# A change to a kernel

A Trainium2 kernel in raw Bass. Each change is traced through the code before it is run; then its result is given, and at the end why.

## The inputs

The reference program's inputs, by name, type and shape:

~~~text
x: float32 [1250, 512]
src: int32 [41250]
dst: int32 [41250]
edge_attr_512: float32 [41250, 512]
L0_gnn_virt_h: float32 [1, 512]
L0_gnn_virt_edge_index: int32 [2, 1]
L0_gnn_Wq: float32 [512, 512]
L0_gnn_Wk: float32 [512, 512]
L0_gnn_Wv: float32 [512, 512]
L0_gnn_bn_gamma: float32 [512]
L0_gnn_bn_beta: float32 [512]
L0_mix_w_qkv: float32 [512, 1536]
L0_mix_w_out: float32 [512, 512]
L0_mix_b_out: float32 [512]
L0_ffn_gate_w: float32 [8, 512]
L0_ffn_w1: float32 [8, 512, 128]
L0_ffn_b1: float32 [8, 128]
L0_ffn_w2: float32 [8, 128, 512]
L0_ffn_b2: float32 [8, 512]
L0_ffn_sw1: float32 [512, 512]
L0_ffn_sb1: float32 [512]
L0_ffn_sw2: float32 [512, 512]
L0_ffn_sb2: float32 [512]
L1_gnn_Wm: float32 [512, 512]
L1_gnn_bm: float32 [512]
L1_gnn_Wu: float32 [512, 1024]
L1_gnn_bu: float32 [512]
L1_gnn_gamma: float32 [512]
L1_gnn_beta: float32 [512]
L1_mix_qkv_w: float32 [1536, 512]
L1_mix_qkv_b: float32 [1536]
L1_mix_out_w: float32 [512, 512]
L1_mix_out_b: float32 [512]
L1_mix_ln_gamma: float32 [512]
L1_mix_ln_beta: float32 [512]
L1_ffn_attn_w: float32 [512, 1]
L1_ffn_attn_b: float32 [1]
L1_ffn_gate_w: float32 [512, 8]
L1_ffn_gate_b: float32 [8]
L1_ffn_w1: float32 [8, 512, 256]
L1_ffn_b1: float32 [8, 256]
L1_ffn_w2: float32 [8, 256, 512]
L1_ffn_b2: float32 [8, 512]
~~~

## The kernel

This version passes the check below. Parts that the changes do not touch are left out, as marked.

~~~python
import concourse.bass as bass
from concourse import mybir
from contextlib import ExitStack
import numpy as np
F32 = mybir.dt.float32
F32R = mybir.dt.float32r
BF16 = mybir.dt.bfloat16
FP16 = mybir.dt.float16
I32 = mybir.dt.int32
U32 = mybir.dt.uint32
U16 = mybir.dt.uint16
ALU = mybir.AluOpType
ACT = mybir.ActivationFunctionType
AX = mybir.AxisListType
ds = bass.ds
N = 1250
D = 512
# ... lines 18 to 20 left out
P = 125
NT = N // P
# ... lines 23 to 30 left out
EPS = 1e-5
class Kernel:
    def __init__(self, nc, ctx):
        self.nc, self.ctx = nc, ctx
        self.banks = ctx.enter_context(nc.psum_tensor("banks", [128, 8, 512], F32))
        self.sems = []
    def sem(self, name):
        self.sems.append(self.nc.alloc_semaphore(name=name))
        return self.sems[-1]
    def clear(self):
        self.nc.clear_and_free_semaphores(self.sems)
        self.nc.all_engine_barrier()
# ... lines 43 to 49 stand in the diff
        def sb(name, shape, dt):
            return ctx.enter_context(nc.sbuf_tensor(name, shape, dt))
# ... lines 52 to 67 left out
        oh_s = sb("oh_s", [128, GC, 3 * SW], BF16)
        oh_d = sb("oh_d", [128, GC, P + 1], F32R)
# ... lines 70 to 75 stand in the diff
        s_all = k.sem("s_all")
        s_tab = k.sem("s_tab")
# ... lines 78 to 80 left out
        s_oh = [k.sem(f"s_oh{c}") for c in range(GC)]
        s_use = [k.sem(f"s_use{c}") for c in range(GC)]
# ... lines 83 to 88 stand in the diff
        banks = k.banks
        block = ctx.enter_context(nc.Block())
        edge_h = edge_attr.rearrange("(c p) f -> c p f", p=EC)
        def visits(eng, t):
            v0 = eng.value_load(tab[0:1, 0, ds(t, 1)], min_val=0, max_val=NT * G)
            v1 = eng.value_load(tab[0:1, 1, ds(t, 1)], min_val=1, max_val=NT * G)
            return v0, v1
        @block.sync
        def _(sp):
            sp.dma_start(idx_i[:, 0, :], src).then_inc(s_idx, 16)
            sp.dma_start(idx_i[:, 1, :], dst).then_inc(s_idx, 16)
            sp.wait_ge(s_tab, 1)
            with sp.Fori(0, NT) as t:
                v0, v1 = visits(sp, t)
                shift = sp.value_load(tab[0:1, 2, ds(t, 1)], min_val=0, max_val=2 * NT * G)
                with sp.Fori(v0, v1) as v:
                    g = sp.snap(nc.s_assert_within(v + shift - NT * G, 0, G - 1))
                    for c in range(GC):
# ... lines 107 to 112 stand in the diff
                      allow_small_or_imprecise_dtypes=True)
            pool.iota(iota_t[:, :, :], [[P, NT], [1, P + 1]], base=0, channel_multiplier=0,
                      allow_small_or_imprecise_dtypes=True)
            pool.iota(tcol[:, 0, :, :], [[P, NT], [0, G]], base=0, channel_multiplier=0,
                      allow_small_or_imprecise_dtypes=True)
            pool.iota(tcol[:, 1, :, :], [[P, NT], [0, G]], base=P, channel_multiplier=0,
                      allow_small_or_imprecise_dtypes=True)
            pool.iota(gnum[:, 0, :, :], [[0, NT], [1, G]], base=1, channel_multiplier=0,
# ... lines 121 to 130 left out
            with pool.Fori(0, NT) as t:
                v0, v1 = visits(pool, t)
                with pool.Fori(v0, v1) as v:
                    for c in POOL_LO:
                        pool.wait_ge(s_hi[c], v + 1)
                        pool.wait_ge(s_use[c], v + 1)
                        pool.tensor_tensor(e_lo[:, c, :], raw[:, c, :], e_hi[:, c, :].bitcast(F32),
# ... lines 138 to 144 stand in the diff
            with act.Fori(0, NT) as t:
                v0, v1 = visits(act, t)
                with act.Fori(v0, v1) as v:
                    for c in range(GC):
                        act.wait_ge(s_raw[c], v * 16 + 16)
                        act.wait_ge(s_use[c], v + 1)
                        act.copy(e_hi[:, c, :], raw[:, c, :]).then_inc(s_hi[c], 1)
                act.wait_ge(s_fin, t + 1)
# ... lines 153 to 168 stand in the diff
            dve.tensor_reduce(gext[:, 0, :], dg, AX.X, ALU.max).then_inc(s_prep, 1)
            dve.tensor_reduce(gext[:, 1, :], dg, AX.X, ALU.min, negate=True).then_inc(s_prep, 1)
# ... lines 171 to 173 left out
            def link(ins):
                step[0] += 1
                ins.then_inc(s_prep, 1)
                dve.wait_ge(s_prep, step[0])
# ... lines 178 to 197 left out
            link(dve.tensor_scalar(tab[:, 2, :], lo, float(NT * G), None, ALU.add))
# ... lines 199 to 205 stand in the diff
                shift = dve.value_load(tab[0:1, 2, ds(t, 1)], min_val=0, max_val=2 * NT * G)
                with dve.Fori(v0, v1) as v:
                    g = dve.snap(nc.s_assert_within(v + shift - NT * G, 0, G - 1))
                    for c in range(GC):
                        chunk = ds(g * GC + c, 1)
                        dve.wait_ge(s_use[c], v + 1)
                        dve.tensor_scalar(oh_s[:, c, :], iota_s[:, :], src_f[:, chunk], None, ALU.is_equal)
                        tile_nodes = iota_t[:, ds(t, 1), :].rearrange("p a f -> p (a f)")
# ... lines 214 to 216 left out
                        if c not in POOL_LO:
# ... lines 218 to 227 stand in the diff
                pe.sem_inc(s_use[c], 1)
            pe.sem_inc(s_tr, 1)
            pe.wait_ge(s_tab, 1)
            with pe.Fori(0, NT) as t:
                v0, v1 = visits(pe, t)
                pe.wait_ge(s_ct, t + 1)
                pe.wait_ge(s_es, t + 1)
# ... lines 235 to 250 left out
                pe.matmul(banks[:P, 3, :], zero_b[:, 0:P], zero_b[:, :], start=False, stop=True).then_inc(s_fin, 1)
                pe.wait_ge(s_ct, t + 2)
                pe.wait_ge(s_tre, t + 1)
# ... lines 254 to 257 left out
class Weights:
    def __init__(self, k, sb, name, pieces, stages=2):
        self.pieces, self.stages = [], stages
        for dram, hi, lo in pieces:
            rows = min(max(1, STAGE // hi.shape[-1]), hi.shape[1])
            self.pieces += [((dram, r, rows), hi[:, r:r + rows], lo[:, r:r + rows])
                            for r in range(0, hi.shape[1], rows)] if len(hi.shape) == 3 else [((dram, 0, 0), hi, lo)]
        self.stage = sb(f"{name}_stage", [128, stages, STAGE], F32)
        self.s_in = [k.sem(f"s_{name}_w_in{b}") for b in range(stages)]
        self.s_hi = k.sem(f"s_{name}_w_hi")
        self.s_lo = k.sem(f"s_{name}_w_lo")
    def view(self, n):
        hi = self.pieces[n][1]
        rows, size = hi.shape[0], hi.free_size()
        flat = self.stage[:rows, n % self.stages, 0:size]
        return flat if len(hi.shape) == 2 else flat.rearrange("p (a b) -> p a b", b=hi.shape[-1])
    def load(self, sp, *chosen, first=0, last=None):
        for n, ((dram, r, rows), _, _) in list(enumerate(self.pieces))[first:last]:
# ... lines 276 to 282 left out
    def high(self, act):
        for n, (_, hi, _) in enumerate(self.pieces):
            act.wait_ge(self.s_in[n % self.stages], 16 * (n // self.stages + 1))
            act.copy(hi, self.view(n)).then_inc(self.s_hi, 1)
    def low(self, dve):
        for n, (_, hi, lo) in enumerate(self.pieces):
# ... lines 289 to 291 left out
        for n, (_, hi, lo) in enumerate(self.pieces):
# ... lines 293 to 296 left out
    def wait(self, pe, pieces=None):
# ... lines 298 to 306 left out
class Normed:
    def __init__(self, k, sb, name, x, mean, rstd, ident, bank, affine=None):
        self.k, self.x, self.mean, self.rstd, self.ident, self.bank = k, x, mean, rstd, ident, bank
        self.affine = affine
        self.xn = sb(f"{name}_xn", [P, 2, D], F32)
        self.hi = sb(f"{name}_hi", [128, KT, 2, P], F32R)
        self.lo = sb(f"{name}_lo", [128, KT, 2, P], F32R)
        self.s_xn = k.sem(f"s_{name}_xn")
        self.s_aff = k.sem(f"s_{name}_aff")
        self.s_xt = k.sem(f"s_{name}_xt")
        self.s_hi = k.sem(f"s_{name}_hi")
        self.s_lo = k.sem(f"s_{name}_lo")
        self.s_used = k.sem(f"s_{name}_used")
# ... lines 320 to 345 left out
    def high(self, act, i):
        for h in range(2):
            act.wait_ge(self.s_xt, 2 * i + h + 1)
            act.wait_ge(self.s_used, i + 1)
            act.copy(self.hi[:, :, h, :], self.psum(h)).then_inc(self.s_hi, 1)
# ... lines 351 to 362 left out
def chain(eng, sem, start=0):
    n = [start]
    def link(ins):
        n[0] += 1
# ... lines 367 to 411 stand in the diff
    with ExitStack() as ctx:
        def sb(name, shape, dt):
            return ctx.enter_context(nc.sbuf_tensor(name, shape, dt))
# ... lines 415 to 417 left out
        with ExitStack() as inner:
            def sbi(name, shape, dt):
                return inner.enter_context(nc.sbuf_tensor(name, shape, dt))
# ... lines 421 to 437 left out
            def _(sp):
                w.load(sp)
                late.load(sp)
            @block.gpsimd
            def _(pool):
                pool.memset(vs[:, :, :, DH:DH + 1], 1.0).then_inc(s_one, 1)
                late.split(pool)
# ... lines 445 to 481 left out
            def _(dve):
                dve.sem_inc(s_kl, 2)
                xt.rows(dve, 0)
                w.low(dve)
                xt.low(dve, 0)
                with dve.Fori(0, NP) as i:
                    xt.rows(dve, i + 1)
                    for a in range(4):
                        dve.wait_ge(s_kh, 4 * i + a + 1)
                        for e, (r0, r1) in enumerate(rows):
                            q0, q1 = rows[1 - e]
                            ins = dve.tensor_tensor(kst[q0:q1, 2 * a + e, kcols(i)], banks[r0:r1, 2 + a % 2, 0:2 * P],
                                                    kst[r0:r1, 2 * a + e, kcols(i)].bitcast(F32), ALU.subtract)
                        ins.then_inc(s_kl, 1)
                    xt.low(dve, i + 1)
# ... lines 497 to 507 left out
        on = sb("on", [P, 2, D // 2], F32)
# ... lines 509 to 522 left out
        block = ctx.enter_context(nc.Block())
        rows = ((0, 64), (64, 128))
# ... lines 525 to 591 left out
        def _(act):
# ... lines 593 to 598 left out
            def out(i, h):
# ... lines 600 to 602 left out
                act.copy(so[:, h % 2, :], banks[:DH + 1, 2 + h % 2, 0:2 * P]).then_inc(s_so, 1)
# ... lines 604 to 623 left out
        def _(dve):
# ... lines 625 to 634 left out
            def divide(i, q):
# ... lines 636 to 641 left out
                dve.reciprocal(zr[:, 1], zr[:, 0]).then_inc(s_n, 1)
# ... lines 643 to 687 left out
def batchnorm_phase(k, x, y, ones_n, gamma, beta):
    nc, banks = k.nc, k.banks
    with ExitStack() as ctx:
        def sb(name, shape, dt):
            return ctx.enter_context(nc.sbuf_tensor(name, shape, dt))
# ... lines 693 to 704 left out
        block = ctx.enter_context(nc.Block())
        def tile(a, t):
            return a[:, ds(t, 1), :].rearrange("p a f -> p (a f)")
        @block.sync
        def _(sp):
            sp.dma_start(row[:, 0, :], gamma.partition_broadcast(P)).then_inc(s_row, 16)
            sp.dma_start(row[:, 1, :], beta.partition_broadcast(P)).then_inc(s_row, 16)
        @block.tensor
        def _(pe):
            for t in range(NT):
                ins = pe.matmul(banks[:P, 0, :], ones_n[:P, :P], y[:, t, :], start=t == 0, stop=t == NT - 1)
            ins.then_inc(s_m, 1)
            pe.sem_inc(s_u, 2)
            for t in range(NT):
                pe.wait_ge(s_s, t + 1)
                pe.matmul(banks[:P, 1, :], ones_n[:P, :P], sq[:, t % 2, :], start=t == 0,
                          stop=t == NT - 1).then_inc(s_u, 1)
        @block.scalar
        def _(act):
            with act.Fori(0, NP) as i:
                for h in range(2):
                    act.wait_ge(s_d, 2 * i + h + 1)
                    act.wait_ge(s_u, 2 * i + h + 1)
                    act.activation(sq[:, h, :], tile(y, 2 * i + h), ACT.Square).then_inc(s_s, 1)
            act.wait_ge(s_c, 1)
            act.activation(inv[:, 1, :], inv[:, 0, :], ACT.Sqrt).then_inc(s_v, 1)
# ... lines 731 to 750 left out
        def _(pool):
            with pool.Fori(0, NP) as i:
                for h in range(2):
                    pool.wait_ge(s_o, 4 * i + 3 + h)
                    pool.tensor_tensor(tile(y, 2 * i + h), tile(y, 2 * i + h), tile(x, 2 * i + h),
                                       ALU.add).then_inc(s_p, 1)
def mix_phase(k, name, x, y, mean, rstd, ident, mask, head_cols, head_rows, wqkv, qkv_b, q_cols, wout, out_b, affine=None, base=None):
    nc, banks = k.nc, k.banks
    with ExitStack() as ctx:
        def sb(nm, shape, dt):
            return ctx.enter_context(nc.sbuf_tensor(f"{name}_{nm}", shape, dt))
        def sem(nm):
            return k.sem(f"s_{name}_{nm}")
# ... lines 764 to 768 left out
        rows = sb("rows", [P, 5, D], F32)
# ... lines 770 to 772 left out
        with ExitStack() as inner:
            def sbi(nm, shape, dt):
                return inner.enter_context(nc.sbuf_tensor(nm, shape, dt))
            wk = [sbi(f"{name}_wk{a}", [128, KT, D], F32R) for a in range(2)]
            wv = [sbi(f"{name}_wv{a}", [128, KT, D], F32R) for a in range(2)]
            wo = [sbi(f"{name}_wo{a}", [128, KT, D], F32R) for a in range(2)]
            wsrc = wqkv.rearrange("(c p) f -> p c f", p=128)
            w = Weights(k, sbi, f"{name}k", [
                (wsrc[:, :, D:2 * D], wk[0][:], wk[1][:]), (wsrc[:, :, 2 * D:3 * D], wv[0][:], wv[1][:])], stages=3)
            late = Weights(k, sbi, f"{name}l", [
                (wout.rearrange("(c p) f -> p c f", p=128), wo[0][:], wo[1][:]),
# ... lines 784 to 789 stand in the diff
            ones = sbi(f"{name}_ones", [P, 2], F32)
            kvm = sbi(f"{name}_kvm", [128, KT, 128], F32)
            ksm = sbi(f"{name}_ksm", [128, KT], F32)
            ks8f = sbi(f"{name}_ks8f", [128, KT, H], F32)
            hcol = sbi(f"{name}_hcol", [128, KT, H], F32)
            hrow = sbi(f"{name}_hrow", [H, KT, 128], F32)
            kvt = [sbi(f"{name}_kvt{a}", [128, KT, 128], F32R) for a in range(2)]
# ... lines 797 to 804 left out
            def _(sp):
                sp.dma_start(rows[:, 2, :], out_b.partition_broadcast(P)).then_inc(s_row, 16)
                sp.dma_start(hcol[:, :, :], head_cols).then_inc(s_row, 16)
                sp.dma_start(hrow[:, :, :], head_rows).then_inc(s_row, 16)
                if affine:
                    sp.dma_start(rows[:, 3, :], affine[0].partition_broadcast(P)).then_inc(s_row, 16)
                    sp.dma_start(rows[:, 4, :], affine[1].partition_broadcast(P)).then_inc(s_row, 16)
                if bias:
                    sp.dma_start(rows[:, 0, :], qkv_b[D:2 * D].partition_broadcast(P)).then_inc(s_row, 16)
                    sp.dma_start(rows[:, 1, :], qkv_b[2 * D:3 * D].partition_broadcast(P)).then_inc(s_row, 16)
                    sp.dma_start(bq[:, :], q_cols).then_inc(s_row, 16)
                w.load(sp)
                late.load(sp)
            nrow = 48 + (32 if affine else 0) + (48 if bias else 0)
            @block.gpsimd
            def _(pool):
                pool.memset(ones[:, :], 1.0).then_inc(s_one, 1)
                late.split(pool)
            @block.tensor
            def _(pe):
# ... lines 825 to 851 left out
                for j in range(KT):
# ... lines 853 to 855 left out
                    ins = product(pe, banks[:, 2 + j, :], kvt, wo, lambda a, b, c: (a[:, c, :], b[:, c, :]), [j])
# ... lines 857 to 862 stand in the diff
                    for h in range(2):
                        if bias:
                            act.wait_ge(s_kb, 2 * i + h + 1)
                            src = kf[:, h, :]
                        else:
                            act.wait_ge(s_kp, 2 * i + h + 1)
                            src = banks[:P, 2 + h, :]
                        act.activation(kx[:, h, 0, :], src, ACT.Exp)
                        act.activation(kx[:, h, 1, :], src, ACT.Relu).then_inc(s_ke, 1)
                    for h in range(2):
                        act.wait_ge(s_kf, 2 * i + h + 1)
                        act.copy(kh[:, h, :], kf[:, h, :]).then_inc(s_kh, 1)
                    for h in range(2):
# ... lines 876 to 879 left out
                        act.copy(vh[:, h, :], vf[:, h, :] if bias else banks[:P, 4 + h, :]).then_inc(s_vh, 1)
                    xt.high(act, i + 1)
                act.wait_ge(s_f, 3)
                act.copy(kvt[0][:, :, :], kvm[:, :, :]).then_inc(s_f, 1)
                for j in range(KT):
                    act.wait_ge(s_w, j + 1)
# ... lines 886 to 891 stand in the diff
                w.low(dve)
                xt.low(dve, 0)
                with dve.Fori(0, NP) as i:
# ... lines 895 to 955 left out
        block = ctx.enter_context(nc.Block())
        def tile(a, t):
            return a[:, ds(t, 1), :].rearrange("p a f -> p (a f)")
# ... lines 959 to 999 left out
        def _(act):
            def elu(i):
# ... lines 1002 to 1006 left out
                for f in range(KT):
                    act.wait_ge(s_qf, KT * i + f + 1)
                    act.copy(qp[0][:, f, :], qf[:, f, :]).then_inc(s_qh, 1)
# ... lines 1010 to 1012 left out
            with act.Fori(0, NP) as i:
                act.wait_ge(s_zr, i + 1)
                act.copy(zs[0][:, :], rz[:, 1, :]).then_inc(s_zh, 1)
                act.wait_ge(s_qz, i + 2)
                act.wait_ge(s_o, 2 * i + 1)
                act.copy(qs[0][:, :, :, :].rearrange("p c h n -> p c (h n)"), qz[:, :, :]).then_inc(s_sh, 1)
# ... lines 1019 to 1021 left out
        def _(dve):
# ... lines 1023 to 1043 left out
            with dve.Fori(0, NP) as i:
# ... lines 1045 to 1047 left out
                dve.reciprocal(rz[:, 1, :], rz[:, 0, :]).then_inc(s_zr, 1)
# ... lines 1049 to 1071 left out
        def _(pool):
            pool.sem_inc(s_y, 2)
            with pool.Fori(0, NP) as i:
                for h in range(2):
                    t = 2 * i + h
                    if once is not None:
                        pool.wait_ge(s_b, t + 1)
                    pool.wait_ge(s_t, t + 3)
                    pool.tensor_tensor(tile(y, t), tile(y, t), tmp[:, h, :], ALU.add).then_inc(s_y, 1)
def eps_of(name):
    return {"mix0": 1e-6, "mix1": 1e-8}[name]
def flat(a, t):
    return a[:, ds(t, 1), :].rearrange("p a f -> p (a f)")
def plain(a, b, c):
    return a[:, c, :], b[:, c, :]
def experts_phase(k, x, mean, rstd, ident, sel, gate_w, w1, sw1, w2, sw2, b1_cols, b2_rows):
    nc, banks = k.nc, k.banks
    EX, FT = 8, 12
    with ExitStack() as ctx:
        def sb(nm, shape, dt):
            return ctx.enter_context(nc.sbuf_tensor(f"moe_{nm}", shape, dt))
        def sem(nm):
            return k.sem(f"s_moe_{nm}")
# ... lines 1095 to 1105 left out
            (w1.rearrange("(c p) f -> p c f", p=128), v1[0][:], v1[1][:])])
        late = Weights(k, sb, "moel", [
# ... lines 1108 to 1113 stand in the diff
        iota8 = sb("iota8", [P, EX], F32)
        g1 = sb("g1", [P, 8, 2, EX], F32)
# ... lines 1116 to 1123 left out
        s_ct = sem("ct")
# ... lines 1125 to 1132 left out
        block = ctx.enter_context(nc.Block())
# ... lines 1134 to 1136 left out
        def _(sp):
            sp.dma_start(b1[:, :], b1_cols).then_inc(s_bl, 16)
            sp.dma_start(hp[0:EX, :, :].rearrange("p a b -> p (a b)"), sel[:, 0:4 * P]).then_inc(s_bl, 16)
            sp.dma_start(hr[0:EX, :, :].rearrange("p a b -> p (a b)"), sel[:, 4 * P:8 * P]).then_inc(s_bl, 16)
            sp.dma_start(g1[0:EX, 0:2, :, :].rearrange("p a b c -> p (a b c)")[:, 0:EX * 128 - 8 * P],
                         sel[:, 8 * P:EX * 128]).then_inc(s_bl, 16)
            w.load(sp)
            late.load(sp)
        @block.gpsimd
        def _(pool):
            pool.iota(iota8[:, :], [[1, EX]], base=0, channel_multiplier=0,
                      allow_small_or_imprecise_dtypes=True).then_inc(s_c0, 1)
            late.split(pool)
        @block.tensor
        def _(pe):
# ... lines 1152 to 1156 left out
            with pe.Fori(0, NP) as i:
# ... lines 1158 to 1163 left out
                for q, f in enumerate(order):
                    if q == 3:
# ... lines 1166 to 1169 left out
                        ins.then_inc(s_ct, 1)
# ... lines 1171 to 1184 left out
                for h in range(2):
# ... lines 1186 to 1191 left out
                        ins = product(pe, out, ht, v2, half_of(h), [f], first=False, last=q == FT - 1)
# ... lines 1193 to 1198 stand in the diff
            with act.Fori(0, NP) as i:
                act.wait_ge(s_gs, LINKS * i + 2)
                act.activation(g1[:, 1], g1[:, 0], ACT.Exp).then_inc(s_ge, 1)
                for q in range(FT + 1):
# ... lines 1203 to 1208 left out
                    if q:
# ... lines 1210 to 1214 left out
                        act.copy(ht[0][:, f, :, :].rearrange("p h n -> p (h n)"),
                                 (hp if f < EX else hr)[:, m % 2, :]).then_inc(s_hh, 1)
                xt.high(act, i + 1)
        @block.vector
# ... lines 1219 to 1224 stand in the diff
            dve.tensor_copy(flat_sel[:, 4 * P:8 * P], hr[0:EX, :, :].rearrange("p a b -> p (a b)")).then_inc(s_c0, 1)
# ... lines 1226 to 1233 left out
            with dve.Fori(0, NP) as i:
                xt.rows(dve, i + 1)
                n = [0]
                def link(ins):
                    n[0] += 1
                    ins.then_inc(s_gs, 1)
                    dve.wait_ge(s_gs, LINKS * i + n[0])
# ... lines 1241 to 1266 left out
                dve.wait_ge(s_ct, i + 1)
# ... lines 1268 to 1290 left out
def graph_phase(k, x, y, mean, rstd, ident, deg, counts_d, esum_d, wm, wu, bias_rows, gamma, beta):
    nc, banks = k.nc, k.banks
    with ExitStack() as ctx:
        def sb(nm, shape, dt):
            return ctx.enter_context(nc.sbuf_tensor(f"gn_{nm}", shape, dt))
        def sem(nm):
            return k.sem(f"s_gn_{nm}")
# ... lines 1298 to 1316 left out
        stats = sb("stats", [P, NT, nc.vector.BN_STATS_DIM], F32)
        mv = sb("mv", [P, NT, 2], F32)
# ... lines 1319 to 1324 left out
        s_ag = sem("ag")
# ... lines 1326 to 1335 left out
        s_ln, s_sq, s_f1, s_f2 = sem("ln"), sem("sq"), sem("f1"), sem("f2")
        block = ctx.enter_context(nc.Block())
# ... lines 1338 to 1340 left out
        def _(sp):
            def load(n):
                t = tile_of(sp, n)
                sp.wait_ge(s_cl, n + 1)
                sp.dma_start(cin[:, :, :], counts_d[ds(t, 1), :, :, :].rearrange("t p a d -> (t p) a d")).then_inc(s_in[0], 16)
                sp.wait_ge(s_e1, n + 1)
                sp.dma_start(ein[:, :], esum_d[ds(t, 1), :, :].rearrange("t p f -> (t p) f")).then_inc(s_in[1], 16)
# ... lines 1348 to 1360 left out
            for landed in s_in:
                sp.wait_ge(landed, (NT + 3) * 16)
        @block.gpsimd
        def _(pool):
            late.split(pool)
            pool.wait_ge(s_row, 32)
            with pool.Fori(0, NT) as t:
                pool.tensor_tensor(flat(y, t), flat(y, t), row[:, 1, :], ALU.add).then_inc(s_yb, 1)
        @block.tensor
        def _(pe):
            def sums(n, h):
# ... lines 1372 to 1377 left out
                ins.then_inc(s_ag, 1)
            pe.sem_inc(xt.s_used, 1)
            pe.sem_inc(s_ag, 1)
# ... lines 1381 to 1388 left out
            with pe.Fori(0, NP) as i:
                pe.wait_ge(s_ge, 2 * i + 1)
                for h in range(2):
# ... lines 1392 to 1396 left out
                    pe.transpose(banks[0:2, 6 + h, 0:P], ag[:, h, D:D + 2], ident[:P, :P]).then_inc(s_at, 1)
# ... lines 1398 to 1423 left out
        def _(act):
            def counts_high(n):
                act.wait_ge(s_in[0], n * 16 + 16)
                act.wait_ge(s_ag, n + 1)
                act.copy(cs[0][:, :, :], cin[:, :, :]).then_inc(s_ch, 1)
            act.sem_inc(s_ge, 1)
            for t in range(NT):
                act.wait_ge(s_xf, t + 1)
                act.copy(xa[0][:, t, :], xf[:, t % 2, :]).then_inc(s_xh, 1)
# ... lines 1433 to 1437 left out
            with act.Fori(0, NP) as i:
                act.wait_ge(s_mp, KT * i + 1)
                act.wait_ge(s_u, 2 * i + 1)
                for h in range(2):
                    act.wait_ge(s_at, 2 * i + h + 3)
                    act.copy(at[0][:, :, h, :], banks[:, 4 + h, 0:KT * P].rearrange("p (c n) -> p c n", n=P))
                    act.copy(gt[:, h, :], banks[0:2, 6 + h, 0:P]).then_inc(s_ah, 1)
                counts_high(2 * i + 3)
                for f in range(KT):
                    act.wait_ge(s_mp, KT * i + f + 2)
                    act.copy(mt[0][:, f, :, :].rearrange("p h n -> p (h n)"), banks[:, 6 + f % 2, 0:2 * P]).then_inc(s_mh, 1)
# ... lines 1449 to 1455 left out
            act.activation(lr[:, 1, :], lr[:, 0, :], ACT.Sqrt).then_inc(s_sq, 1)
        @block.vector
        def _(dve):
# ... lines 1459 to 1462 left out
            def average(n, h):
                t = tile_of(dve, n)
                dve.wait_ge(s_in[1], n * 16 + 16)
                dve.wait_ge(s_ag, n + 2)
# ... lines 1467 to 1470 left out
                dve.tensor_scalar(ag[:, h, 0:D], ag[:, h, 0:D], rd[:, 1, ds(t, 1)], None, ALU.mult).then_inc(s_e2, 1)
# ... lines 1472 to 1500 left out
            with dve.Fori(0, NP) as i:
# ... lines 1502 to 1520 left out
                for h in range(2):
# ... lines 1522 to 1524 left out
                    dve.tensor_tensor(flat(x, t), xf[:, h, :], og[:, h, :], ALU.add).then_inc(s_go, 1)
                xt.low(dve, i + 1)
                for h in range(2):
                    t = 2 * i + h
                    dve.wait_ge(s_go, t + 3)
                    dve.bn_stats(flat(stats, t), flat(x, t)).then_inc(s_bs, 1)
            dve.wait_ge(s_bs, NT)
            for t in range(NT):
                dve.bn_aggr(mv[:, t, :], stats[:, t, :]).then_inc(s_bs, 1)
            dve.wait_ge(s_bs, 2 * NT)
            dve.tensor_scalar(lr[:, 0, :], mv[:, :, 1], EPS, None, ALU.add).then_inc(s_ln, 1)
            dve.wait_ge(s_sq, 1)
            dve.reciprocal(lr[:, 2, :], lr[:, 1, :]).then_inc(s_ln, 1)
# ... lines 1538 to 1550 left out
def pooled_phase(k, x, mean, rstd, ident, attn_w, attn_b, gate_w, gate_b, w1, b1_cols, w2, b2):
    nc, banks = k.nc, k.banks
    EX, HT, TOP = 8, 2, 2
    with ExitStack() as ctx:
        def sb(nm, shape, dt):
            return ctx.enter_context(nc.sbuf_tensor(f"po_{nm}", shape, dt))
        def sem(nm):
            return k.sem(f"s_po_{nm}")
# ... lines 1559 to 1561 left out
        with ExitStack() as inner:
            def sbi(nm, shape, dt):
                return inner.enter_context(nc.sbuf_tensor(f"po_{nm}", shape, dt))
# ... lines 1565 to 1569 left out
            xw = sbi("xw", [P, 2, D], F32)
            sc = sbi("sc", [P, 2, NT], F32)
            top = sbi("top", [128, 2], F32)
            glob = sbi("glob", [128, 1], F32)
            tot = sbi("tot", [128, 1], F32)
            pl = sbi("pl", [128, KT], F32)
            r1 = sbi("r1", [1, 8, EX], F32)
# ... lines 1577 to 1582 stand in the diff
            @block.sync
            def _(sp):
                sp.dma_start(aw[:, :], attn_w.partition_broadcast(P)).then_inc(s_in, 16)
                sp.dma_start(ab[:, :], attn_b.partition_broadcast(P)).then_inc(s_in, 16)
                sp.dma_start(gw[:, :, :], gate_w.rearrange("(c p) e -> p c e", p=128)).then_inc(s_in, 16)
                sp.dma_start(gb[:, :], gate_b.partition_broadcast(1)).then_inc(s_in, 16)
            @block.gpsimd
            def _(pool):
                pool.memset(ones[:, :], 1.0)
                pool.iota(iota8[:, :], [[1, EX]], base=0, channel_multiplier=0,
                          allow_small_or_imprecise_dtypes=True).then_inc(s_c, 1)
                pool.wait_ge(s_s, 4)
# ... lines 1595 to 1600 stand in the diff
                        dve.tensor_scalar(xa[:, t, :], x[:, t, :], mean[:, t:t + 1], rstd[:, t:t + 1], ALU.subtract,
                                          ALU.mult).then_inc(s_x, 1)
                    if t >= 2:
                        dve.wait_ge(s_m, t - 1)
                        dve.tensor_reduce(sc[:, 0, t - 2:t - 1], xw[:, t % 2, :], AX.X, ALU.add).then_inc(s_w, 1)
                    if 1 <= t <= NT:
                        dve.wait_ge(s_x, t)
# ... lines 1608 to 1643 left out
                link(dve.reciprocal(r0[:, 7:8], r0[:, 6:7]))
                link(dve.tensor_scalar(gn[:, :], r0[:, 3:5], r0[:, 7:8], None, ALU.mult))
                dve.sem_inc(s_gb, 1)
                dve.wait_ge(s_gb, 2)
# ... lines 1648 to 1653 stand in the diff
                act.activation(r1[:, 2], r1[:, 1], ACT.Exp).then_inc(s_ge, 1)
            @block.tensor
# ... lines 1656 to 1701 left out
        block = ctx.enter_context(nc.Block())
        @block.sync
        def _(sp):
            e = [sp.value_load(chosen[0:1, j:j + 1], min_val=0, max_val=EX - 1) for j in range(TOP)]
            for j in range(TOP):
                sp.dma_start(b1[:, j * HT:(j + 1) * HT], b1_cols[ds(e[j], 1)].rearrange("a p f -> (a p) f"))\
                  .then_inc(s_b1, 16)
            w.load(sp, e)
            late.load(sp, e)
        @block.gpsimd
        def _(pool):
            late.split(pool)
# ... lines 1714 to 1739 left out
        def _(act):
# ... lines 1741 to 1744 left out
            with act.Fori(0, NP) as i:
                for f in range(FT):
# ... lines 1747 to 1751 left out
                    act.copy(ht[0][:, f, :, :].rearrange("p h n -> p (h n)"), hf[:, f % 2, :]).then_inc(s_hh, 1)
# ... lines 1753 to 1781 left out
def graph_transformer(nc, x_in, src, dst, edge_attr, ident_in, mask_in, head_cols, head_rows, sel_in, mean_in,
# ... lines 1783 to 1787 left out
    counts_d = nc.dram_tensor("edge_counts", [NT, P, NT, P], U16).ap()
    esum_d = nc.dram_tensor("edge_sums", [NT, P, D], F32).ap()
    with ExitStack() as ctx:
        k = Kernel(nc, ctx)
        ident = k.keep("ident", [128, 128], F32)
        mask = k.keep("mask", [128, 128], F32)
        ones_n = k.keep("ones_n", [128, 128], F32)
        mean = k.keep("mean", [P, NT], F32)
        rstd = k.keep("rstd", [P, NT], F32)
# ... lines 1797 to 1808 stand in the diff
                        sp.dma_start(ident[:, :], ident_in).then_inc(s_const, 16)
# ... lines 1810 to 1849 stand in the diff
                @block.sync
                def _(sp):
                    for t in range(NT):
                        sp.dma_start(out[t * P:(t + 1) * P, :], y[:, t, :]).then_inc(s_out, 16)
                    sp.wait_ge(s_out, NT * 16)
# ... lines 1855 to 1904 left out
~~~

## The check

Each version is built for the chip and then run in the instruction-level simulator with its race detector on. The run must end, and the outputs must be finite and agree with the reference within bounds. A version can fail by a data race, a semaphore race, a deadlock, NaN or inf, wrong values, a read of memory that it has not written, or a refusal by the build. The simulator fills memory that was never written with NaN and refuses most reads of bytes that still belong to an earlier tile.

## Change 1, to the kernel above

~~~diff
--- before.py
+++ after.py
@@ -43,7 +43,7 @@
         self.sems = []
     def keep(self, name, shape, dt):
         return self.ctx.enter_context(self.nc.sbuf_tensor(name, shape, dt))
-def edge_phase(k, src, dst, edge_attr, counts, esum, deg, ident):
+def edge_phase(k, src, dst, edge_attr, counts, counts_d, esum_d, deg, ident, x_in, x, stats):
     nc = k.nc
     ctx = ExitStack()
     with ctx:
@@ -70,6 +70,7 @@
         oh_db = sb("oh_db", [128, GC, P + 1], BF16)
         zero_b = sb("zero_b", [128, D], BF16)
         ct = sb("ct", [128, 3 * SW], F32)
+        es = sb("es", [P, D], F32)
         s_idx = k.sem("s_idx")
         s_iota = k.sem("s_iota")
         s_prep = k.sem("s_prep")
@@ -83,6 +84,10 @@
         s_fin = k.sem("s_fin")
         s_ct = k.sem("s_ct")
         s_es = k.sem("s_es")
+        s_ste = k.sem("s_ste")
+        s_stc = k.sem("s_stc")
+        s_x = k.sem("s_x")
+        s_xu = k.sem("s_xu")
         s_deg = k.sem("s_deg")
         s_tr = k.sem("s_tr")
         s_tre = k.sem("s_tre")
@@ -107,6 +112,9 @@
                         sp.wait_ge(s_lo[c], v + 1)
                         sp.dma_start(raw[:, c, :], edge_h[ds(GC * g + c, 1), :, :].rearrange("a p f -> (a p) f"))\
                           .then_inc(s_raw[c], 16)
+            sp.wait_ge(s_stc, NT * 16)
+            sp.wait_ge(s_ste, NT * 16 + 16)
+            sp.wait_ge(s_x, NT * 16 + 16)
         @block.gpsimd
         def _(pool):
             pool.iota(iota_s[:, :], [[1, 3 * SW]], base=0, channel_multiplier=0,
@@ -138,7 +146,11 @@
                                            ALU.subtract).then_inc(s_lo[c], 1)
         @block.scalar
         def _(act):
-            act.sem_inc(s_deg, 1)
+            def rows_of(t):
+                act.dma_start(flat(x, t), x_in[ds(t * P, P), :]).then_inc(s_x, 16)
+            rows_of(0)
+            act.sem_inc(s_es, 1)
+            act.sem_inc(s_ste, 16)
             act.sem_inc(s_ct, 1)
             act.sem_inc(s_tre, 1)
             act.wait_ge(s_tab, 1)
@@ -153,16 +165,28 @@
                 act.wait_ge(s_tr, t + 1)
                 act.wait_ge(s_deg, t + 1)
                 act.copy(ct[:P, :].rearrange("p (b f) -> p b f", b=3), banks[:P, 0:3, 0:SW]).then_inc(s_ct, 1)
+                act.wait_ge(s_ste, t * 16 + 16)
+                act.copy(es[:, :], banks[:P, 3, :]).then_inc(s_es, 1)
                 act.wait_ge(s_tr, t + 2)
                 act.copy(counts[:, ds(t, 1), 0:8, :].rearrange("p t (b a) f -> p (t b) (a f)", b=2),
                                banks[:P, 4:6, 0:4 * P])
                 act.copy(counts[:, ds(t, 1), 8:NT, :].rearrange("p t a f -> p (t a f)"),
                                banks[:P, 6, 0:2 * P]).then_inc(s_tre, 1)
+                act.wait_ge(s_xu, t + 1)
+                rows_of(act.snap(nc.s_assert_within((t + 1) % NT, 0, NT - 1)))
+                act.wait_ge(s_es, t + 2)
+                act.dma_start(esum_d[ds(t, 1), :, :].rearrange("t p f -> (t p) f"),
+                              es[:, :]).then_inc(s_ste, 16)
+                act.wait_ge(s_tre, t + 2)
+                act.dma_start(counts_d[ds(t, 1), :, :, :].rearrange("t p a d -> (t p) a d"),
+                              counts[:, ds(t, 1), :, :].rearrange("p t a d -> p (t a) d")).then_inc(s_stc, 16)
+            stats.root(act)
         @block.vector
         def _(dve):
             dve.wait_ge(s_idx, 32)
             dve.tensor_copy(src_f[:, :], idx_i[:, 0, :]).then_inc(s_prep, 1)
             dve.tensor_copy(dst_f[:, :], idx_i[:, 1, :]).then_inc(s_prep, 1)
+            dve.memset(ct[:, :], 0.0)
             dve.memset(zero_b[:, :], 0.0).then_inc(s_prep, 1)
             dve.wait_ge(s_prep, 3)
             dg = dst_f[:, :].rearrange("p (g c) -> p g c", c=GC)
@@ -199,7 +223,6 @@
             for c in range(GC):
                 if c not in POOL_LO:
                     dve.sem_inc(s_lo[c], 1)
-            dve.sem_inc(s_es, 1)
             dve.sem_inc(s_tab, 1)
             with dve.Fori(0, NT) as t:
                 v0, v1 = visits(dve, t)
@@ -218,10 +241,16 @@
                             dve.wait_ge(s_hi[c], v + 1)
                             dve.tensor_tensor(e_lo[:, c, :], raw[:, c, :], e_hi[:, c, :].bitcast(F32),
                                               ALU.subtract).then_inc(s_lo[c], 1)
-                dve.wait_ge(s_fin, t + 1)
-                dve.wait_ge(s_ct, t + 2)
-                dve.tensor_reduce(deg[:, ds(t, 1)], ct[:P, :], AX.X, ALU.add).then_inc(s_deg, 1)
-                dve.tensor_copy(esum[:, ds(t, 1), :].rearrange("p a f -> p (a f)"), banks[:P, 3, :]).then_inc(s_es, 1)
+                stats.tile(dve, t, s_x)
+                dve.wait_ge(stats.s_bn, t + 1)
+                dve.sem_inc(s_xu, 1)
+                before = dve.snap(nc.s_assert_within((t + NT - 1) % NT, 0, NT - 1))
+                dve.wait_ge(s_ct, t + 1)
+                dve.tensor_reduce(deg[:, ds(before, 1)], ct[:P, :], AX.X, ALU.add).then_inc(s_deg, 1)
+            dve.wait_ge(s_ct, NT + 1)
+            dve.wait_ge(s_deg, NT)
+            dve.tensor_reduce(deg[:, NT - 1:NT], ct[:P, :], AX.X, ALU.add)
+            stats.finish(dve)
         @block.tensor
         def _(pe):
             for c in range(GC):
@@ -367,45 +396,47 @@
         ins.then_inc(sem, 1)
         eng.wait_ge(sem, n[0])
     return link
-def statistics(k, name, x, mean, rstd, again=None):
-    nc = k.nc
-    with ExitStack() as ctx:
-        stats = ctx.enter_context(nc.sbuf_tensor(f"{name}_stats", [P, NT, nc.vector.BN_STATS_DIM], F32))
-        mv = ctx.enter_context(nc.sbuf_tensor(f"{name}_mv", [P, NT, 2], F32))
-        var = ctx.enter_context(nc.sbuf_tensor(f"{name}_var", [P, 2, NT], F32))
-        s_bn = k.sem(f"s_{name}_bn")
-        s_ag = k.sem(f"s_{name}_ag")
-        s_st = k.sem(f"s_{name}_st")
-        s_sq = k.sem(f"s_{name}_sq")
-        block = ctx.enter_context(nc.Block())
-        @block.vector
-        def _(dve):
-            with dve.Fori(0, NT) as t:
-                dve.bn_stats(stats[:, ds(t, 1), :].rearrange("p a f -> p (a f)"),
-                             x[:, ds(t, 1), :].rearrange("p a f -> p (a f)")).then_inc(s_bn, 1)
-            dve.wait_ge(s_bn, NT)
-            for t in range(NT):
-                dve.bn_aggr(mv[:, t, :], stats[:, t, :]).then_inc(s_ag, 1)
-            dve.wait_ge(s_ag, NT)
-            link = chain(dve, s_st)
-            link(dve.tensor_copy(mean[:, 0:NT], mv[:, :, 0]))
-            link(dve.tensor_scalar(var[:, 0, :], mv[:, :, 1], EPS, None, ALU.add))
-            dve.wait_ge(s_sq, 1)
-            link(dve.reciprocal(rstd[:, 0:NT], var[:, 1, :]))
-            if again is not None:
-                link(dve.tensor_tensor(var[:, 0, :], rstd[:, 0:NT], rstd[:, 0:NT], ALU.mult))
-                link(dve.tensor_tensor(var[:, 0, :], var[:, 0, :], mv[:, :, 1], ALU.mult))
-                link(dve.tensor_scalar(var[:, 0, :], var[:, 0, :], EPS, None, ALU.add))
-                dve.wait_ge(s_sq, 2)
-                link(dve.reciprocal(again[:, 0:NT], var[:, 1, :]))
-                link(dve.tensor_tensor(again[:, :], again[:, :], rstd[:, :], ALU.mult))
-        @block.scalar
-        def _(act):
-            act.wait_ge(s_st, 2)
-            act.activation(var[:, 1, :], var[:, 0, :], ACT.Sqrt).then_inc(s_sq, 1)
-            if again is not None:
-                act.wait_ge(s_st, 6)
-                act.activation(var[:, 1, :], var[:, 0, :], ACT.Sqrt).then_inc(s_sq, 1)
+class Stats:
+    def __init__(self, k, sb, name, x, mean, rstd, again=None):
+        self.x, self.mean, self.rstd, self.again = x, mean, rstd, again
+        self.stats = sb(f"{name}_stats", [P, NT, k.nc.vector.BN_STATS_DIM], F32)
+        self.mv = sb(f"{name}_mv", [P, NT, 2], F32)
+        self.var = sb(f"{name}_var", [P, 2, NT], F32)
+        self.s_bn = k.sem(f"s_{name}_bn")
+        self.s_ag = k.sem(f"s_{name}_ag")
+        self.s_st = k.sem(f"s_{name}_st")
+        self.s_sq = k.sem(f"s_{name}_sq")
+    def tile(self, dve, t, landed=None):
+        if landed is not None:
+            dve.wait_ge(landed, t * 16 + 16)
+        dve.bn_stats(flat(self.stats, t), flat(self.x, t)).then_inc(self.s_bn, 1)
+    def tiles(self, dve):
+        with dve.Fori(0, NT) as t:
+            self.tile(dve, t)
+    def finish(self, dve):
+        mean, rstd, again, mv, var = self.mean, self.rstd, self.again, self.mv, self.var
+        dve.wait_ge(self.s_bn, NT)
+        for t in range(NT):
+            dve.bn_aggr(mv[:, t, :], self.stats[:, t, :]).then_inc(self.s_ag, 1)
+        dve.wait_ge(self.s_ag, NT)
+        link = chain(dve, self.s_st)
+        link(dve.tensor_copy(mean[:, :], mv[:, :, 0]))
+        link(dve.tensor_scalar(var[:, 0, :], mv[:, :, 1], EPS, None, ALU.add))
+        dve.wait_ge(self.s_sq, 1)
+        link(dve.reciprocal(rstd[:, :], var[:, 1, :]))
+        if again is not None:
+            link(dve.tensor_tensor(var[:, 0, :], rstd[:, :], rstd[:, :], ALU.mult))
+            link(dve.tensor_tensor(var[:, 0, :], var[:, 0, :], mv[:, :, 1], ALU.mult))
+            link(dve.tensor_scalar(var[:, 0, :], var[:, 0, :], EPS, None, ALU.add))
+            dve.wait_ge(self.s_sq, 2)
+            link(dve.reciprocal(again[:, :], var[:, 1, :]))
+            link(dve.tensor_tensor(again[:, :], again[:, :], rstd[:, :], ALU.mult))
+    def root(self, act):
+        act.wait_ge(self.s_st, 2)
+        act.activation(self.var[:, 1, :], self.var[:, 0, :], ACT.Sqrt).then_inc(self.s_sq, 1)
+        if self.again is not None:
+            act.wait_ge(self.s_st, 6)
+            act.activation(self.var[:, 1, :], self.var[:, 0, :], ACT.Sqrt).then_inc(self.s_sq, 1)
 def attention_phase(k, x, y, mean, rstd, counts, ident, Wq, Wk, Wv):
     nc = k.nc
     banks = k.banks
@@ -784,6 +815,7 @@
                 (wsrc[:, :, 0:D], wq[0][:], wq[1][:])])
             xt = Normed(k, sbi, f"{name}k", x, mean, rstd, ident, 0, gb)
             kx = sbi(f"{name}_kx", [P, 2, 2, D], F32)
+            stats = Stats(k, sbi, f"{name}s", x, base[0], base[1], again=rstd) if base else None
             kf = sbi(f"{name}_kf", [P, 2, D], F32)
             kh, kl, vh, vl = (sbi(f"{name}_{nm}", [P, 2, D], F32R) for nm in ("kh", "kl", "vh", "vl"))
             vf = sbi(f"{name}_vf", [P, 2, D], F32) if bias else None
@@ -857,6 +889,8 @@
                     ins.then_inc(s_w, 1)
             @block.scalar
             def _(act):
+                if stats:
+                    stats.root(act)
                 w.high(act)
                 xt.high(act, 0)
                 with act.Fori(0, NP) as i:
@@ -886,6 +920,9 @@
                     act.copy(kvw[0][:, j, :], banks[:, 2 + j, :]).then_inc(s_wh, 1)
             @block.vector
             def _(dve):
+                if stats:
+                    stats.tiles(dve)
+                    stats.finish(dve)
                 dve.wait_ge(s_row, nrow)
                 dve.memset(banks[:, 6:8, :], 0.0).then_inc(s_one, 1)
                 xt.rows(dve, 0)
@@ -1108,6 +1145,7 @@
             (w2.rearrange("e p f -> p e f"), v2[0][:, 0:EX], v2[1][:, 0:EX]),
             (sw2.rearrange("(c p) f -> p c f", p=128), v2[0][:, EX:], v2[1][:, EX:])])
         xt = Normed(k, sb, "moex", x, mean, rstd, ident, 0)
+        stats = Stats(k, sb, "st1", x, mean, rstd)
         ht = [sb(f"ht{a}", [128, FT, 2, P], F32R) for a in range(2)]
         hr = sb("hr", [128, 2, 2 * P], F32)
         hp = sb("hp", [128, 2, 2 * P], F32)
@@ -1193,6 +1231,7 @@
                     ins.then_inc(s_o, 1)
         @block.scalar
         def _(act):
+            stats.root(act)
             w.high(act)
             xt.high(act, 0)
             act.wait_ge(s_bl, 64)
@@ -1219,6 +1258,8 @@
         def _(dve):
             dve.sem_inc(s_hl, 3)
             dve.sem_inc(s_y, 2)
+            stats.tiles(dve)
+            stats.finish(dve)
             dve.wait_ge(s_bl, 64)
             flat_sel = sel_r[:, :, :].rearrange("p e m -> p (e m)")
             dve.tensor_copy(flat_sel[:, 0:4 * P], hp[0:EX, :, :].rearrange("p a b -> p (a b)"))
@@ -1577,6 +1618,7 @@
             r0 = sbi("r0", [1, 8], F32)
             gn = sbi("gn", [1, TOP], F32)
             iota8 = sbi("iota8", [1, EX], F32)
+            stats = Stats(k, sbi, "st3", x, mean, rstd)
             s_in, s_c, s_x, s_m, s_w, s_s = sem("in"), sem("c"), sem("x"), sem("m"), sem("w"), sem("s")
             s_all, s_e, s_pl, s_gl, s_ge, s_gb = sem("all"), sem("e"), sem("pl"), sem("gl"), sem("ge"), sem("gb")
             block = inner.enter_context(nc.Block())
@@ -1595,6 +1637,8 @@
                 pool.partition_all_reduce(glob[:, :], top[:, 0:1], 128, bass.bass_isa.ReduceOp.max).then_inc(s_all, 1)
             @block.vector
             def _(dve):
+                stats.tiles(dve)
+                stats.finish(dve)
                 dve.wait_ge(s_in, 64)
                 for t in range(NT + 2):
                     if t < NT:
@@ -1648,6 +1692,7 @@
                 dve.tensor_copy(gcol[:, :], banks[:P, 3, 0:TOP])
             @block.scalar
             def _(act):
+                stats.root(act)
                 act.wait_ge(s_s, 5)
                 act.activation(sc[:, 1, :], sc[:, 0, :], ACT.Exp, bias=top[:P, 1:2]).then_inc(s_e, 1)
                 act.wait_ge(s_s, 10)
@@ -1797,12 +1842,14 @@
         again = k.keep("again", [P, NT], F32)
         deg = k.keep("deg", [P, NT], F32)
         s_const = k.sem("s_const")
-        s_x = k.sem("s_x")
-        s_store = k.sem("s_store")
-        with ExitStack() as outer:
-            counts = outer.enter_context(nc.sbuf_tensor("counts", [P, NT, NT, P], U16))
+        with ExitStack() as rows:
+            x = rows.enter_context(nc.sbuf_tensor("rows_x", [P, NT, D], F32))
+            y = rows.enter_context(nc.sbuf_tensor("rows_y", [P, NT, D], F32))
             with ExitStack() as inner:
-                esum = inner.enter_context(nc.sbuf_tensor("esum", [P, NT, D], F32))
+                def sb(name, shape, dt):
+                    return inner.enter_context(nc.sbuf_tensor(name, shape, dt))
+                counts = sb("counts", [P, NT, NT, P], U16)
+                stats = Stats(k, sb, "st0", x, mean, rstd)
                 with nc.Block() as block:
                     @block.sync
                     def _(sp):
@@ -1810,40 +1857,17 @@
                         sp.dma_start(mask[:, :], mask_in).then_inc(s_const, 16)
                         sp.dma_start(ones_n[:, :], mean_in).then_inc(s_const, 16)
                         sp.wait_ge(s_const, 48)
-                edge_phase(k, src, dst, edge_attr, counts, esum, deg, ident)
-                with nc.Block() as block:
-                    @block.sync
-                    def _(sp):
-                        for t in range(NT):
-                            sp.dma_start(counts_d[t], counts[:, t, :, :]).then_inc(s_store, 16)
-                            sp.dma_start(esum_d[t], esum[:, t, :]).then_inc(s_store, 16)
-                        sp.wait_ge(s_store, 2 * NT * 16)
-        with ExitStack() as rows:
-            x = rows.enter_context(nc.sbuf_tensor("rows_x", [P, NT, D], F32))
-            y = rows.enter_context(nc.sbuf_tensor("rows_y", [P, NT, D], F32))
-            with ExitStack() as inner:
-                counts = inner.enter_context(nc.sbuf_tensor("counts_back", [P, NT, NT, P], U16))
-                with nc.Block() as block:
-                    @block.sync
-                    def _(sp):
-                        for t in range(NT):
-                            sp.dma_start(x[:, t, :], x_in[t * P:(t + 1) * P, :]).then_inc(s_x, 16)
-                            sp.dma_start(counts[:, t, :, :], counts_d[t]).then_inc(s_x, 16)
-                        sp.wait_ge(s_x, 2 * NT * 16)
-                statistics(k, "st0", x, mean, rstd)
+                edge_phase(k, src, dst, edge_attr, counts, counts_d, esum_d, deg, ident, x_in, x, stats)
                 attention_phase(k, x, y, mean, rstd, counts, ident, wq, wk, wv)
             batchnorm_phase(k, x, y, ones_n, bn_gamma, bn_beta)
             k.clear()
             mix_phase(k, "mix0", x, y, mean, rstd, ident, mask, head_cols, head_rows, mix0_wqkv, None, None, mix0_wout, mix0_bout)
             x, y = y, x
-            statistics(k, "st1", x, mean, rstd)
             experts_phase(k, x, mean, rstd, ident, sel_in, f0_gate, f0_w1, f0_sw1, f0_w2, f0_sw2, f0_b1, f0_b2)
             k.clear()
-            statistics(k, "st2", x, mean, rstd, again)
             mix_phase(k, "mix1", x, y, mean, again, ident, mask, head_cols, head_rows, mix1_wqkv, mix1_b, mix1_bq, mix1_wout, mix1_bout,
                       affine=(mix1_gamma, mix1_beta), base=(mean, rstd))
             graph_phase(k, x, y, mean, rstd, ident, deg, counts_d, esum_d, gn_wm, gn_wu, gn_bias, gn_gamma, gn_beta)
-            statistics(k, "st3", y, mean, rstd)
             pooled_phase(k, y, mean, rstd, ident, f1_attn_w, f1_attn_b, f1_gate_w, f1_gate_b, f1_w1, f1_b1, f1_w2, f1_b2)
             s_out = k.sem("s_out")
             with nc.Block() as block:
~~~

### Trace

1. Hunks in order.
- `edge_phase` signature: `esum` goes; `counts_d`, `esum_d`, `x_in`, `x`, `stats` come.
- New SBUF `es` [125, 512] F32; new semaphores `s_ste`, `s_stc`, `s_x`, `s_xu`.
- SP: three closing waits.
- ACT: first row load, initial increments moved or dropped; per tile a bank 3 copy, a row load, an `esum_d` store and a `counts_d` store; then `stats.root`.
- DVE: memset of `ct`; the `s_es` preset goes; per tile `bn_stats`, and the degree of the tile before; last degree and `stats.finish` after the loop.
- `statistics` becomes class `Stats`, without its own block.
- mix, experts and pooled phases: `Stats` tensors, `root` on ACT, `tiles`/`finish` on DVE.
- Top level: `x`, `y`, `counts`, `st0` tensors live from the start; store and reload blocks and `statistics` calls go.

2. `es` and bank 3. ACT presets `s_es` to 1 and `s_ste` to 16. At t=0 PE passes `pe.wait_ge(s_es, t + 1)`, and its last bank 3 matmul raises `s_fin`. ACT passes `act.wait_ge(s_fin, t + 1)`, then `act.wait_ge(s_ste, t * 16 + 16)` at 16, copies, and `s_es` becomes 2. The store waits `s_es` >= 2. At t=1 the wait is 32, reachable only when the t=0 store has fully landed. At t=9 it is 160; the last store brings 176, which SP awaits as `NT * 16 + 16`. Can PE overwrite bank 3 during the copy? Tile t+1 needs `s_es` >= t+2, which the copy itself raises. DVE no longer touches bank 3, so no second reader remains.

3. `ct` and `s_deg`. Does dropping `act.sem_inc(s_deg, 1)` hang ACT? At t=0 `act.wait_ge(s_deg, t + 1)` needs 1. DVE at t=0 waits `s_ct` >= 1, which ACT presets, reduces the zeroed `ct` into `deg[9]`, and raises `s_deg` to 1. ACT then writes `ct`, `s_ct` = 2. At t=1 DVE waits 2 and writes `deg[0]`; `s_deg` = 2 lets ACT overwrite. At t=5 it writes `deg[4]`; at t=9 `deg[8]`. After the loop `s_ct` >= 11 comes with tile 9's copy and `deg[9]` is written again; `dve.wait_ge(s_deg, NT)` orders that after the dummy write. ACT's overwrite is also held by `s_tr` >= t+1, so PE's transposes of the old `ct` are over.

4. Is the first reduce's read of `ct` initialised? `dve.memset(ct[:, :], 0.0)` has no increment, but the `zero_b` memset after it does, and `dve.wait_ge(s_prep, 3)` follows. The Trainium skill gives VectorE a strict FIFO queue; the later memset's completion increment and the many linked operations after it separate the pair. The same wait counts remain valid because the `ct` memset adds nothing to `s_prep`.

5. Row loads. `rows_of(0)` raises `s_x` to 16. DVE at t=0 waits 16, runs `bn_stats`, waits `s_bn` >= 1, raises `s_xu` to 1. ACT then loads row tile 1. At t=5 the wait is 96 and only loads 0 to 5 can have been issued, since load 6 needs `s_xu` >= 6. So no two loads are in flight on `s_x`, and the warning about DMAs sharing one semaphore does not bite. At t=9 ACT reloads tile 0: is that a race with its `bn_stats`? That read completed before `s_xu` reached 1. The total is 11*16 = 176, SP's `NT * 16 + 16`. The reload writes the same bytes and has landed before SP leaves the block.

6. `counts`. The store at t waits `s_tre` >= t+2; the preset is 1 and tile t's last counts copy makes it t+2. The first of the two copies has no increment; the Trainium skill states that ScalarE is strict FIFO, and the increment rides on the second. Store shapes are [125, 10, 125] U16 on both sides. Several counts stores may overlap on `s_stc`, but its only wait is the full 160. Nothing rewrites a stored tile.

7. Cycle search. ACT at tile t needs `s_deg` t+1 and `s_xu` t+1 from DVE's tile t. DVE's tile t needs ACT's `s_hi` for that tile (issued earlier in the same ACT iteration), PE's `s_use`, row load t (issued in ACT's tile t-1) and `s_ct` t+1 (ACT's tile t-1). PE's tile t starts from ACT's tile t-1 and ends its transposes after `s_ct` t+2, which ACT raises once DVE is through. `s_xu` precedes the `s_ct` wait in DVE's program. Every edge points to earlier work. DVE's dropped `s_fin` wait guarded only its bank 3 read and the `ct` read; the former is gone and the latter is covered by `s_ct`.

8. `Stats` itself. DVE's chain: copy of the mean (1), `EPS` add (2), ACT's first root at `s_st` >= 2, reciprocal (3), then 4, 5, 6, the second root at 6, reciprocal, product. The second root overwrites `var[:, 1]` after step 3 has read it. In mix1, `mean` is `base[0]`, `rstd` is `base[1]` and the phase's `rstd` is `again`, which matches the old st2 arguments. `flat` is a module function, resolved when called.

9. Placement in the later phases. In experts DVE calls `stats.tiles`, `stats.finish` before its `s_bl` wait, and ACT's `root` is first. `finish` waits only on its own semaphores and `s_sq`, so nothing circular appears. In pooled, `xa` is computed by DVE after `finish`; in mix1 `xt.rows(dve, 0)` also comes after. The last reciprocal or product is linked, so its bytes have landed before those reads. The block bodies of mix and experts that read `mean` elsewhere are partly left out.

10. Operands. ACT and SP are the two HWDGE issuers by the Trainium skill's account, so `act.dma_start` is legal, with equal dtypes on both sides. The new ACT copy reads PSUM and writes F32 SBUF. The moving SBUF address in `flat(x, t)` and `% NT` on a register are builder matters that the Trainium skill does not settle; the skill does say that the DGE table holds the SBUF base.

11. Space. The edge phase exchanges `esum` (20480 B per partition) for `x` and `y` (40960), plus `es` (2048) and `st0`: 240 + 80 + 80 = 400. Growth is about 22.4 KiB, but `GC` and the edge tensors are partly left out, so no total forms. Experts, mix1 and pooled grow by 400 B each; experts borrows `hp`, `hr` and `g1` as staging, which hints at tightness, but `STAGE` is left out.

12. Weighing. No printed line yields a race, hang or wrong value. The riskiest new access is ACT's reload of `x` tile 0 and the row loads generally; `act.wait_ge(s_xu, t + 1)` closes it, with SP's 176 at the end. The residual risk is space, in the edge phase or experts, which cannot be totalled. The forecast is a pass.

Verdict before the run: it passes the check (chance of passing: 79 in 100).

### Result

The version passed the check.

## Why change 1 passed

A near version failed with a semaphore race:

~~~text
SemaphoreRace: Activation (I-7694) waits for semaphore $143 s_ste >= 48, which can be met by Activation (I-392) (incremented it to 48) and also by Activation (I-392) (incremented it to 64): on hardware the wait may pass after either.
~~~

From that version to this one:

~~~diff
--- before.py
+++ after.py
@@ -71,5 +71,5 @@
         zero_b = sb("zero_b", [128, D], BF16)
         ct = sb("ct", [128, 3 * SW], F32)
-        es = sb("es", [P, 2, D], F32)
+        es = sb("es", [P, D], F32)
         s_idx = k.sem("s_idx")
         s_iota = k.sem("s_iota")
@@ -114,5 +114,5 @@
                           .then_inc(s_raw[c], 16)
             sp.wait_ge(s_stc, NT * 16)
-            sp.wait_ge(s_ste, NT * 16 + 32)
+            sp.wait_ge(s_ste, NT * 16 + 16)
             sp.wait_ge(s_x, NT * 16 + 16)
         @block.gpsimd
@@ -151,5 +151,5 @@
             rows_of(0)
             act.sem_inc(s_es, 1)
-            act.sem_inc(s_ste, 32)
+            act.sem_inc(s_ste, 16)
             act.sem_inc(s_ct, 1)
             act.sem_inc(s_tre, 1)
@@ -167,6 +167,5 @@
                 act.copy(ct[:P, :].rearrange("p (b f) -> p b f", b=3), banks[:P, 0:3, 0:SW]).then_inc(s_ct, 1)
                 act.wait_ge(s_ste, t * 16 + 16)
-                slot = act.snap(nc.s_assert_within(t % 2, 0, 1))
-                act.copy(es[:, ds(slot, 1), :].rearrange("p a f -> p (a f)"), banks[:P, 3, :]).then_inc(s_es, 1)
+                act.copy(es[:, :], banks[:P, 3, :]).then_inc(s_es, 1)
                 act.wait_ge(s_tr, t + 2)
                 act.copy(counts[:, ds(t, 1), 0:8, :].rearrange("p t (b a) f -> p (t b) (a f)", b=2),
@@ -178,5 +177,5 @@
                 act.wait_ge(s_es, t + 2)
                 act.dma_start(esum_d[ds(t, 1), :, :].rearrange("t p f -> (t p) f"),
-                              es[:, ds(slot, 1), :].rearrange("p a f -> p (a f)")).then_inc(s_ste, 16)
+                              es[:, :]).then_inc(s_ste, 16)
                 act.wait_ge(s_tre, t + 2)
                 act.dma_start(counts_d[ds(t, 1), :, :, :].rearrange("t p a d -> (t p) a d"),
~~~

The place most easily broken is the staging buffer `es` and its single counter `s_ste`, which every `esum_d` store shares. ACT presets it with `act.sem_inc(s_ste, 16)` and, before refilling `es`, runs `act.wait_ge(s_ste, t * 16 + 16)`. At t=1 that is 32, so store 0 must be complete; at t=2 it is 48, and store 1 was issued only after the wait for 32. One store at most is in flight, so each threshold has one increment that can meet it. The last store brings 176, SP's `NT * 16 + 16`.

The near version had two slots and a preset of 32. At t=1 the wait of 32 passed on the preset alone, so stores 0 and 1 could be in flight together. At t=2 the wait of 48 could be met by either one: the message names I-392 twice, reaching 48 and 64. Slot 0 could then be refilled while store 0 was unfinished.

The rule is in the message and in the Trainium skill's DMA page: engines finish independently, so DMAs in flight should not share a semaphore whose partial count is awaited. The `s_x` loads keep it through `s_xu`, which allows one load at a time; `s_stc` keeps it by waiting only for the full 160.

The trace in hindsight. The forecast was right. Step 2 decided it: the wait of 32 at t=1 is "reachable only when the t=0 store has fully landed", which leaves one store in flight. Step 5 applied the shared-semaphore warning by name, but to `s_x`; step 12 ranked the row loads as riskiest, whereas the near version broke at `s_ste`. The 240 B in step 11 presumes a `BN_STATS_DIM` of 6, which is not printed. The space total and the order of the left-out PE lines also rested on unseen code; the pass settles that the build fits and that the phases end without deadlock or a reported race in the simulator. Chip behaviour is not run.

To carry over. When stores or loads inside a loop share one counting semaphore, work out from its preset and wait thresholds how many DMAs can be in flight at each wait. If two can, and the wait counts one of them but not the other, one semaphore per slot, one transfer at a time or a wait that counts both is needed.
